# Causal masking of the diagonal score blocks and the score and value-product schedule in the attention phase

A Trainium2 kernel in raw Bass, reviewed for correctness before it was run.

## The reference

~~~python
import numpy as np
import jax
import jax.numpy as jnp
def _softmax(x, axis=-1):
    return jax.nn.softmax(x, axis=axis)
def _gelu(x):
    return jax.nn.gelu(x, approximate=True)
def _silu(x):
    return jax.nn.silu(x)
def _sigmoid(x):
    return jax.nn.sigmoid(x)
def _layernorm(x, axis=-1, eps=1e-05):
    m = jnp.mean(x, axis=axis, keepdims=True)
    v = jnp.var(x, axis=axis, keepdims=True)
    return (x - m) / jnp.sqrt(v + eps)
def _scatter_add(tgt, idx, src, axis=0):
    return tgt.at[idx].add(src)
def _segment_sum(src, seg, n):
    return jax.ops.segment_sum(src, seg, n)
kernel_name = 'mk_prb_d1_jaxref_r4_d58d8e'
def setup_inputs(seed: int=0):
    np.random.seed(seed)
    _w = jnp.asarray
    def _L0_attn_setup():
        import jax, jax.numpy as jnp
        import numpy as np
        D_MODEL = 256
        N_HEADS = 16
        D_HEAD = D_MODEL // N_HEADS
        SEQ = 1024
        BATCH = 1
        key = jax.random.key(seed)
        kx, kq, kk, kv, ko = jax.random.split(key, 5)
        scale = (1.0 / D_MODEL) ** 0.5
        return {'x': jax.random.normal(kx, (BATCH, SEQ, D_MODEL), dtype=jnp.float32), 'W_Q': jax.random.normal(kq, (D_MODEL, D_MODEL), dtype=jnp.float32) * scale, 'W_K': jax.random.normal(kk, (D_MODEL, D_MODEL), dtype=jnp.float32) * scale, 'W_V': jax.random.normal(kv, (D_MODEL, D_MODEL), dtype=jnp.float32) * scale, 'W_o': jax.random.normal(ko, (D_MODEL, D_MODEL), dtype=jnp.float32) * scale}
    _L0_attn_in = _L0_attn_setup()
    def _L0_ffn_setup():
        import jax, jax.numpy as jnp
        import numpy as np
        E = 16
        F_C = 2.0
        D = 256
        I = 4 * D
        IS = 2 * D
        B, S = (4, 256)
        key = jax.random.key(seed)
        ks = jax.random.split(key, 8)
        w = 0.02
        return {'hidden_states': jax.random.normal(ks[0], (B, S, D), dtype=jnp.float32), 'gate_w': jax.random.normal(ks[1], (E, D), dtype=jnp.float32) * w, 'Wg': jax.random.normal(ks[2], (E, I, D), dtype=jnp.float32) * w, 'Wu': jax.random.normal(ks[3], (E, I, D), dtype=jnp.float32) * w, 'Wd': jax.random.normal(ks[4], (E, D, I), dtype=jnp.float32) * w, 'Sg': jax.random.normal(ks[5], (IS, D), dtype=jnp.float32) * w, 'Su': jax.random.normal(ks[6], (IS, D), dtype=jnp.float32) * w, 'Sd': jax.random.normal(ks[7], (D, IS), dtype=jnp.float32) * w}
    _L0_ffn_in = _L0_ffn_setup()
    _d = {'L0_attn_x': _L0_attn_in['x'], 'L0_attn_W_Q': _L0_attn_in['W_Q'], 'L0_attn_W_K': _L0_attn_in['W_K'], 'L0_attn_W_V': _L0_attn_in['W_V'], 'L0_attn_W_o': _L0_attn_in['W_o'], 'L0_ffn_gate_w': _L0_ffn_in['gate_w'], 'L0_ffn_Wg': _L0_ffn_in['Wg'], 'L0_ffn_Wu': _L0_ffn_in['Wu'], 'L0_ffn_Wd': _L0_ffn_in['Wd'], 'L0_ffn_Sg': _L0_ffn_in['Sg'], 'L0_ffn_Su': _L0_ffn_in['Su'], 'L0_ffn_Sd': _L0_ffn_in['Sd']}
    _x0 = _d['L0_attn_x']
    _d['L0_attn_x'] = jax.random.normal(jax.random.fold_in(jax.random.key(seed), 1), (1, 4096, 256), dtype=_x0.dtype)
    del _x0
    return _d
def reference(L0_attn_x, L0_attn_W_Q, L0_attn_W_K, L0_attn_W_V, L0_attn_W_o, L0_ffn_gate_w, L0_ffn_Wg, L0_ffn_Wu, L0_ffn_Wd, L0_ffn_Sg, L0_ffn_Su, L0_ffn_Sd):
    def _L0_attn_ref(x, W_Q, W_K, W_V, W_o):
        import jax, jax.numpy as jnp
        import numpy as np
        D_MODEL = 256
        N_HEADS = 16
        D_HEAD = D_MODEL // N_HEADS
        SEQ = 1024
        BATCH = 1
        B, S, _ = x.shape
        def heads(w):
            return (x @ w).reshape(B, S, N_HEADS, D_HEAD).transpose(0, 2, 1, 3)
        Q, K, V = (heads(W_Q), heads(W_K), heads(W_V))
        scores = jnp.einsum('bhqd,bhkd->bhqk', Q, K) / D_HEAD ** 0.5
        causal = jnp.triu(jnp.full((S, S), -jnp.inf, dtype=scores.dtype), k=1)
        scores = scores + causal
        probs = jax.nn.softmax(scores, axis=-1)
        out = jnp.einsum('bhqk,bhkd->bhqd', probs, V)
        out = out.transpose(0, 2, 1, 3).reshape(B, S, D_MODEL)
        return out @ W_o
    def _L0_ffn_ref(hidden_states, gate_w, Wg, Wu, Wd, Sg, Su, Sd):
        import jax, jax.numpy as jnp
        import numpy as np
        E = 16
        F_C = 2.0
        D = 256
        I = 4 * D
        IS = 2 * D
        B, S = (4, 256)
        b, s, d = hidden_states.shape
        T = b * s
        C = int(T * F_C / E)
        flat_x = hidden_states.reshape(T, d)
        logits = flat_x @ gate_w.T
        scores = jax.nn.softmax(logits, axis=-1).T
        topk_weight, topk_idx = jax.lax.top_k(scores, C)
        xg = flat_x[topk_idx]
        g = jnp.einsum('ecd,eid->eci', xg, Wg)
        u = jnp.einsum('ecd,eid->eci', xg, Wu)
        h = jax.nn.gelu(g, approximate=False) * u
        eo = jnp.einsum('eci,edi->ecd', h, Wd)
        eo = eo * topk_weight[..., None]
        flat_out = jnp.zeros_like(flat_x).at[topk_idx.reshape(-1)].add(eo.reshape(-1, d))
        out = flat_out.reshape(b, s, d)
        sg = hidden_states @ Sg.T
        su = hidden_states @ Su.T
        shared = jax.nn.gelu(sg, approximate=False) * su @ Sd.T
        return out + shared
    x = L0_attn_x
    xn = _layernorm(x, axis=-1)
    x = x + _L0_attn_ref(xn, L0_attn_W_Q, L0_attn_W_K, L0_attn_W_V, L0_attn_W_o) + _L0_ffn_ref(xn, L0_ffn_gate_w, L0_ffn_Wg, L0_ffn_Wu, L0_ffn_Wd, L0_ffn_Sg, L0_ffn_Su, L0_ffn_Sd)
    return x
_drawn_inputs = setup_inputs
def setup_inputs(seed=0):
    import zlib
    import numpy as np
    out = dict(_drawn_inputs(seed))
    spreads = {}
    factors = {'L0_ffn_gate_w': 8.0,
     'L0_ffn_Wg': 8.0,
     'L0_ffn_Wu': 8.0,
     'L0_ffn_Wd': 8.0,
     'L0_attn_W_Q': 8.0,
     'L0_attn_W_K': 8.0,
     'L0_attn_W_V': 8.0,
     'L0_attn_W_o': 8.0,
     'L0_ffn_Sg': 8.0,
     'L0_ffn_Su': 8.0,
     'L0_ffn_Sd': 8.0}
    for name, (base, spread) in spreads.items():
        noise = np.random.default_rng([zlib.crc32(name.encode()), seed]).standard_normal(out[name].shape)
        drawn = base * np.exp(spread * noise) if base else spread * noise
        out[name] = jnp.asarray(drawn.astype(out[name].dtype))
    for name, factor in factors.items():
        out[name] = (out[name] * factor).astype(out[name].dtype)
    return out
~~~

## The kernel before

This version produced NaN or inf:

~~~text
NonfiniteError: dt.float32@a_ps0_set:[[512, 128], [1, 512]]_acted has 43 nonfinite elements, 0.06561279296875%
~~~

Parts that the change does not touch are left out, as marked.

~~~python
import concourse.bass as bass
from concourse import mybir
from contextlib import ExitStack
F32 = mybir.dt.float32
F32R = mybir.dt.float32r
BF16 = mybir.dt.bfloat16
I32 = mybir.dt.int32
U32 = mybir.dt.uint32
ACT = mybir.ActivationFunctionType
ALU = mybir.AluOpType
AX = mybir.AxisListType
P = 128
T = 4096
D = 256
DC = D // P
H = 16
DH = D // H
E = 16
CAP = 2 * T // E
IE = 4 * D
IS = 2 * D
NT = T // P
GT = 512
NG = T // GT
TG = GT // P
VW = 32
HG = 4
NHG = H // HG
TERMS = [(0, 0), (0, 1), (1, 0)]
KR = len(TERMS) * DH
KM = KR + 2
HALF = P // 2
TW = D + E
NEG = -1e30
EPS = 1e-5
class Core:
    def __init__(self, nc, ctx):
        self.nc, self.ctx = nc, ctx
    def sb(self, name, shape, dt=F32):
        return self.ctx.enter_context(self.nc.sbuf_tensor(name, shape, dt))
    def bank(self, name, dt=F32, n=1):
        return self.ctx.enter_context(self.nc.psum_tensor(name, [P, 512 * n], dt))
    def sem(self, name):
        return self.ctx.enter_context(self.nc.semaphore(name))
# ... lines 45 to 57 left out
def constants(nc, k):
# ... lines 59 to 66 left out
    with nc.Block() as block:
        @block.gpsimd
        def _(eng):
            fills = [(k.identf, 0.0), (k.onesf, 1.0), (k.onesb, 1.0), (k.before, 1.0)]
            fills += [(b, 0.0) for b in (*k.half, *k.maskqk, *k.maskkq)]
            for buf, v in fills:
                eng.memset(buf[:, :], v).then_inc(s, 1)
            eng.wait_ge(s, len(fills))
            for buf, op, base, ch, st, fill in [
                (k.identf, ALU.not_equal, 0, 1, -1, 1.0),
                (k.before, ALU.is_gt, 0, -1, 1, 0.0),
            ]:
                eng.affine_select(out=buf[:, :], in_=buf[:, :], pattern=[[st, P]], compare_op=op, fill=fill,
                                  base=base, channel_multiplier=ch).then_inc(s, 1)
            for i in range(2):
                rows = slice(i * HALF, (i + 1) * HALF)
                eng.wait_ge(s, len(fills) + 2 + 6 * i)
                for n in range(2):
                    for buf, op, ch, st, fill in [
# ... lines 86 to 88 left out
                    ]:
                        eng.affine_select(out=buf[rows, :], in_=buf[rows, :], pattern=[[st, P]], compare_op=op,
                                          fill=fill, base=ch * n * HALF, channel_multiplier=ch).then_inc(s, 1)
def project(nc, k, x, wq, wk, wv, gate, shared):
    ctx = ExitStack()
    c = Core(nc, ctx)
    with ctx:
        X = [c.sb(f"p_x{s}", [P, TG, D]) for s in range(2)]
        XN = [c.sb(f"p_xn{s}", [P, TG, D]) for s in range(2)]
        XS = [c.sb(f"p_xs{s}", [P, DC, GT]) for s in range(2)]
        WQK = c.sb("p_wqk", [P, 2, DC, D])
        WVG = c.sb("p_wvg", [P, DC, D + E])
        VP = [c.sb(f"p_v{s}", [P, TG, H, VW]) for s in range(2)]
        PTS = [c.sb(f"p_parts{s}", [P, 4, 2, GT], F32R) for s in range(2)]
        ST = c.sb("p_st", [P, TG, 6])
        MV = c.sb("p_mv", [P, TG, 2])
        VE = c.sb("p_ve", [P, TG])
        SD = c.sb("p_sd", [P, TG])
        Y0 = c.sb("p_y0", [P, TG])
        Y1 = c.sb("p_y1", [P, TG])
        RS = c.sb("p_rs", [P, TG])
# ... lines 110 to 126 left out
        with nc.Block() as block:
            @block.sync
            def _(eng):
# ... lines 130 to 166 left out
                eng.wait_ge(k.soft.s_dq, 16)
                eng.wait_ge(s_shd, 16 * len(shared))
                for s in range(2):
                    eng.wait_ge(s_tab[s], 16 * (NG // 2))
# ... lines 171 to 174 left out
            def _(eng):
# ... lines 176 to 181 left out
                NORM = TG + 1 + 5
# ... lines 183 to 316 left out
class Scores:
# ... lines 318 to 336 left out
    def gpsimd(self, eng):
        k = self.k
        eng.iota(k.IOTA[:, :], [[1, 32]], base=0, channel_multiplier=0, allow_small_or_imprecise_dtypes=True)
        eng.iota(k.PCOL[:, :], [[1, 1]], base=0, channel_multiplier=1, allow_small_or_imprecise_dtypes=True)
        eng.iota(k.TROW[:, :], [[P, NT]], base=0, channel_multiplier=0, allow_small_or_imprecise_dtypes=True)
        eng.memset(k.ZB[:, :], 0.0)
        eng.memset(k.RUN[:, :, :], 1.0).then_inc(self.s_io, 1)
# ... lines 344 to 348 left out
    def sync(self, eng):
        eng.wait_ge(self.s_st, 1)
        eng.dma_start(self.k.table.rearrange("(t p) w -> p t w", p=P)[:, :, D:TW],
                      self.ST[:, :, :]).then_inc(self.s_dq, 16)
    def vector(self, eng):
# ... lines 354 to 362 left out
        ch(eng.tensor_tensor(SC[:, :, :], SC[:, :, :], wide, ALU.mult))
        eng.tensor_copy(ST[:, :, :], by_t).then_inc(self.s_st, 1)
        ch(eng.memset(k.TH[:, :], 0))
        ch(eng.memset(k.BIT[:, :], 1 << 30))
        count(eng, k, ch)
def count(eng, k, step):
    step(eng.tensor_tensor(k.CAND[:, :], k.TH[:, :], k.BIT[:, :], ALU.bitwise_or))
    step(eng.tensor_tensor(k.GE[:, :, :], k.SC[:, :, :],
                           k.CAND[:, :, None].bitcast(F32).to_broadcast([P, E, NT]), ALU.is_ge))
    eng.tensor_reduce(k.CN[:, :], k.GE[:, :, :], AX.X, ALU.add).then_inc(k.s_cn, 1)
    step(eng.tensor_scalar(k.BIT[:, :], k.BIT[:, :], 1, None, ALU.logical_shift_right))
# ... lines 374 to 388 left out
class Lists:
# ... lines 390 to 434 left out
    def slots_pe(self, eng, banks, acc):
        k, flat = self.k, lambda b: b[:, :, :].rearrange("p e t -> p (e t)")
        for n, (ps, w, m) in enumerate(zip(banks, (k.onesb, k.before) * 2, (self.ABV,) * 2 + (self.EQU,) * 2)):
            eng.wait_ge(self.s_msk, n // 2 + 1)
            last = eng.matmul(ps[:, :], w[:, :], flat(m), start=True, stop=True)
        last.then_inc(self.s_pre, 1)
        eng.matmul(acc[:, :], k.ZB[:, 0:P], k.ZB[:, :], start=True, stop=False, skip_group_check=True)
    def rows_dve(self, eng, t, s):
        k = self.k
# ... lines 444 to 452 left out
    def rows_pe(self, eng, t, s, acc):
        eng.wait_ge(self.s_oh, t + 1)
        for q in range(E // 4):
            last = eng.matmul(acc[:, q * P:(q + 1) * P],
                              self.OHI[s][:, 4 * q:4 * q + 4, :, :].rearrange("p e a b -> p (e a b)"),
                              self.OLO[s][:, 4 * q:4 * q + 4, :].rearrange("p e l -> p (e l)"),
                              start=False, stop=False, skip_group_check=True)
        last.then_inc(self.s_ohf, 1)
    def finish_pe(self, eng, acc, out):
        k = self.k
        eng.matmul(acc[:, :], k.ZB[:, 0:P], k.ZB[:, :], start=False, stop=True,
                   skip_group_check=True).then_inc(self.s_acc, 1)
        eng.wait_ge(self.s_idf, 1)
        v = self.IDF[:, :].rearrange("p (q m) -> p q m", m=P)
# ... lines 467 to 484 left out
def attend(nc, k, shared):
    ctx = ExitStack()
    c = Core(nc, ctx)
    NQ = T // GT
    NB = TG
    NKB = T // P
    BANKS, HEADS, SLOTS, PBUF = 4, 3, 7, 3
    TILES = [(g, j) for g in range(NHG) for j in (range(NQ) if g % 2 == 0 else range(NQ - 1, -1, -1))]
    LAST = len(TILES) - 1
    BLOCKS = [NB * (j + 1) for _, j in TILES]
    START = [sum(BLOCKS[:t]) for t in range(len(TILES) + 1)]
    ALL = START[-1]
    BLOCK = [(t, b) for t in range(len(TILES)) for b in range(BLOCKS[t])]
    with ctx:
        KT = [c.sb(f"a_k{n}", [HALF + KM, 2, T], F32R) for n in range(2)]
        QT = [c.sb(f"a_q{n}", [HALF + KM, 2, GT], F32R) for n in range(SLOTS)]
        V = [c.sb(f"a_v{n}", [P, NKB, HG * VW]) for n in range(2)]
        PR = [c.sb(f"a_p{n}", [P, HG, GT]) for n in range(PBUF)]
        MP = [c.sb(f"a_mp{n}", [P, HG * NB, NQ]) for n in range(2)]
        NM = [c.sb(f"a_nm{n}", [P, HG * NB]) for n in range(2)]
        NMX = [c.sb(f"a_nb{n}", [HG * NB, 2, P], F32R) for n in range(2)]
        OT = [c.sb(f"a_ot{n}", [P, GT]) for n in range(2)]
        RD = [c.sb(f"a_rd{n}", [P, NB, HG]) for n in range(2)]
        AN = [c.sb(f"a_an{n}", [P, NB, HG * DH]) for n in range(2)]
        pM = [c.bank(f"a_pm{n}") for n in range(BANKS)]
        pS = [c.bank(f"a_ps{n}") for n in range(HEADS)]
        pO = c.bank("a_po")
        s_kv = [[c.sem(f"a_kv{p}{n}") for n in range(NQ)] for p in range(2)]
        s_q = [c.sem(f"a_sq{n}") for n in range(SLOTS)]
        s_nq = [c.sem(f"a_nq{n}") for n in range(SLOTS)]
        s_one, s_mb, s_mf, s_nm, s_sp = (c.sem(f"a_{n}") for n in ("one", "mb", "mf", "snm", "sp"))
        s_st, s_ex, s_sel, s_pv, s_ev, s_rd = (c.sem(f"a_{n}") for n in ("st", "ex", "sel", "pv", "ev", "srd"))
        s_as = [c.sem(f"a_as{n}") for n in range(2)]
        s_ws, s_wh, s_wl = (c.sem(f"a_{n}") for n in ("sws", "wh", "wl"))
        soft = k.soft
        SPAN = 5
        BITS = 32
        CHUNK = 3 * P
        def columns(t, r, kc):
            return GT if kc < TILES[t][1] else (r + 1) * P
        def units(t):
            out = []
            for kc in range(TILES[t][1] + 1):
                for r in range(NB):
                    both = 2 * columns(t, r, kc) <= GT
                    out += [("unit", t, heads, r, kc, i) for heads in ([(0, 1)] if both else [(0,), (1,)]) for i in range(2)]
            return out
        UNITS = [units(t) for t in range(LAST + 1)]
        def skipped(blk):
            t, b = BLOCK[blk]
            return max(0, b - NB * TILES[t][1]) * P
        def diagonal(blk):
            t, b = BLOCK[blk]
            return b >= NB * TILES[t][1]
        def cost(u):
            if u[0] == "unit":
                return len(u[2]) * columns(u[1], u[3], u[4]) + 62
            return {"max": 700, "out": 900, "bit": 2000}[u[0]]
        def windows():
            todo = []
            for blk in range(ALL):
                both = 2 * (GT - skipped(blk)) <= GT
                todo.append([("score", blk, heads, i) for heads in ([(0, 1)] if both else [(0,), (1,)]) for i in range(2)])
            out, issued, blk, pv, col = [], {}, 0, 0, skipped(0)
            while pv < ALL:
                items, pieces, room = [], [], CHUNK
                while blk < ALL and len(items) < HEADS and (blk < pv + PBUF):
                    items.append((blk, len(todo[blk]) - 1))
                    todo[blk].pop()
                    if not todo[blk]:
                        issued[blk] = len(out)
                        blk += 1
                short = blk < ALL and len(items) < HEADS
                while pv < ALL and pv in issued and (room > 0 or short):
                    if issued[pv] + 1 + diagonal(pv) > len(out) and not short and blk < ALL:
                        break
                    end = min(GT, col + max(room, P) // P * P)
                    pieces.append((pv, col, end))
                    room -= end - col
                    col = end
                    if col == GT:
                        tile = BLOCK[pv][0]
                        pv += 1
                        short = False
                        if pv < ALL:
                            col = skipped(pv)
                            if BLOCK[pv][0] != tile:
                                break
                out.append((items, pieces))
            return out
        WINDOWS = windows()
        BEGIN = {BLOCK[blk][0]: n for n, (items, _) in reversed(list(enumerate(WINDOWS))) for blk, _ in items}
        OVER = {BLOCK[blk][0]: n for n, (_, pieces) in enumerate(WINDOWS) for blk, _, end in pieces}
        def plan():
            n = len(WINDOWS)
            others = [[] for _ in range(n)]
            for t in range(LAST):
                others[OVER[t] + 1].append(("out", t))
            for b in range(BITS):
                others[BEGIN[LAST] - 5 * (BITS - b)].append(("bit", b))
            length = [100 + sum(60 + GT - skipped(blk) for blk, _ in items) / 2 + sum(2 * (y - x) for _, x, y in pieces)
                      for items, pieces in WINDOWS]
            at = [sum(length[:w]) for w in range(n + 1)]
            due = [BEGIN[t] - SPAN for t in range(LAST + 1)]
            first = [u for t in range(LAST + 1) if due[t] <= 0 for u in UNITS[t] + [("max", t)]]
            rest = [u for t in range(LAST + 1) if due[t] > 0 for u in UNITS[t] + [("max", t)]]
            goals = []
            for t in range(LAST + 1):
                if due[t] > 0:
                    done = sum(cost(u) for u in rest if u[1] <= t) + sum(cost(u) for ls in others[:due[t]] for u in ls)
                    goals.append((at[due[t]], done))
            lists, done, owed = [], 0, 0
            for w in range(n):
                rate = max([(y - done) / (x - at[w]) for x, y in goals if x > at[w]], default=0)
                room = rate * length[w] - sum(cost(u) for u in others[w])
                done += sum(cost(u) for u in others[w])
                lists.append([])
                while rest and room >= cost(rest[0]) / 2:
                    t = rest[0][1]
                    if t >= SLOTS and w < BEGIN[t - SLOTS + 1] + 5:
                        break
                    room -= cost(rest[0])
# ... lines 607 to 609 left out
                for u in lists[w]:
                    assert u[0] != "max" or w < due[u[1]], (u, w)
            assert not rest
            return first, lists
        FIRST, LISTS = plan()
        def stream():
            out, tile = [], 0
            left = {blk: [(heads, i) for heads in ([(0, 1)] if 2 * (GT - skipped(blk)) <= GT else [(0,), (1,)])
                          for i in range(2)] for blk in range(ALL)}
            for (items, pieces), ls in zip(WINDOWS, LISTS):
                us, row = [u for u in ls if u[0] == "unit"], []
                for blk, _ in items:
                    want = 1 - us[0][5] if us else 1 - tile
                    h = next((h for h in left[blk] if h[1] == want), left[blk][0])
                    left[blk].remove(h)
                    row.append(("score", blk, *h))
                    tile = h[1]
                    if us:
                        u = next((u for u in us if u[5] != tile), us[0])
                        us.remove(u)
                        row.append(u)
                        tile = u[5]
                row += us
                row += [("piece", *piece) for piece in pieces]
                row += [u for u in ls if u[0] != "unit"]
                out.append(row)
            return out
        STREAM = stream()
        TAIL = [("out", LAST)]
        USES = FIRST + [u for row in STREAM for u in row if u[0] not in ("score", "piece")] + TAIL
        AT = {u: n for n, u in enumerate(USES)}
        IN = {u: w for w, row in enumerate(STREAM) for u in row}
        SCORES = [u for row in STREAM for u in row if u[0] == "score"]
        NTH = {u: n for n, u in enumerate(SCORES)}
        SCORED = [max(n for u, n in NTH.items() if u[1] == blk) + 1 for blk in range(ALL)]
        DIAG = [sum(diagonal(q) for q in range(blk + 1)) for blk in range(ALL)]
        FINAL = {t: max(n for n, u in enumerate(USES) if u[0] == "unit" and u[1] == t) for t in range(LAST + 1)}
        qv = k.qkd.rearrange("w t (a i d) n -> w t i d a n", i=2, d=DH)
        vv = k.vd.rearrange("(b p) w -> p b w", p=P)
        av = k.attn.rearrange("(b p) w -> p b w", p=P)
        KV = 16 * (2 * len(TERMS) + 1)
        QS = 16 * 2 * len(TERMS)
        MS = 16 * 2 * 2
        with nc.Block() as block:
            @block.sync
            def _(eng):
                def fetch_q(t):
                    g, j = TILES[t]
                    for n, (tq, _) in enumerate(TERMS):
                        for i in range(2):
                            row = i * HALF + n * DH
                            eng.dma_start(QT[t % SLOTS][row:row + DH, :, :].bitcast(F32),
                                          qv[0, tq, i, :, 2 * g:2 * g + 2, j * GT:(j + 1) * GT]
                                          ).then_inc(s_q[t % SLOTS], 16)
                def fetch_kv(g, n):
                    for m, (_, tk) in enumerate(TERMS):
                        for i in range(2):
                            row = i * HALF + m * DH
                            eng.dma_start(KT[g % 2][row:row + DH, :, n * GT:(n + 1) * GT].bitcast(F32),
                                          qv[1, tk, i, :, 2 * g:2 * g + 2, n * GT:(n + 1) * GT]
                                          ).then_inc(s_kv[g % 2][n], 16)
                    eng.dma_start(V[g % 2][:, n * NB:(n + 1) * NB, :],
                                  vv[:, n * NB:(n + 1) * NB, g * HG * VW:(g + 1) * HG * VW]
                                  ).then_inc(s_kv[g % 2][n], 16)
                def store_rows(t):
                    g, j = TILES[t]
                    eng.wait_ge(s_mf, BANKS + AT["out", t] + 1)
                    eng.dma_start(av[:, j * NB:(j + 1) * NB, g * HG * DH:(g + 1) * HG * DH],
                                  AN[t % 2][:, :, :]).then_inc(s_as[t % 2], 16)
                def store_max(t):
                    eng.wait_ge(s_mf, BANKS + AT["max", t] + 1)
                    for n in range(2):
                        for i in range(2):
                            row = i * HALF + KR + n
                            eng.dma_start(QT[t % SLOTS][row:row + 1, :, :].bitcast(F32).rearrange("o a n -> o (a n)"),
                                          NMX[t % 2][i * 2 * NB:(i + 1) * 2 * NB, n, :].bitcast(F32)
                                          ).then_inc(s_nq[t % SLOTS], 16)
                for n in range(NQ):
                    if n < SLOTS:
                        fetch_q(n)
                    eng.wait_ge(s_one, 2 * n + 2)
                    fetch_kv(0, n)
                for t in range(LAST + 1):
                    if ("max", t) not in IN:
                        store_max(t)
                for n, w in enumerate(shared):
# ... lines 696 to 698 left out
                for n in range(NQ):
                    fetch_kv(1, n)
                for w in range(len(WINDOWS)):
                    for t in range(LAST + 1):
                        if SLOTS <= t and w == BEGIN[t - SLOTS + 1] + 1:
                            eng.wait_ge(s_st, SCORED[START[t - SLOTS + 1] - 1])
                            fetch_q(t)
                        if IN.get(("max", t)) == w - 1:
# ... lines 707 to 709 left out
                    for g in range(2, NHG):
                        n = w - OVER[(g - 1) * NQ - 1] - 5
                        if 0 <= n < NQ:
                            eng.wait_ge(s_pv, START[(g - 1) * NQ])
                            fetch_kv(g, n)
                store_rows(LAST)
                for t in range(2):
                    eng.wait_ge(s_as[t], 16 * (LAST + 1) // 2)
                for t in range(LAST + 1 - SLOTS, LAST + 1):
                    eng.wait_ge(s_q[t % SLOTS], QS * (t // SLOTS + 1))
                    eng.wait_ge(s_nq[t % SLOTS], MS * (t // SLOTS + 1))
                for p in range(2):
                    for n in range(NQ):
                        eng.wait_ge(s_kv[p][n], KV * NHG // 2)
            @block.gpsimd
            def _(eng):
                for p in range(2):
                    for n in range(NQ):
                        for i in range(2):
                            eng.memset(KT[p][i * HALF + 2 * DH:i * HALF + KM, :, n * GT:(n + 1) * GT].bitcast(F32),
                                       1.0).then_inc(s_one, 1)
                            eng.wait_ge(s_one, 2 * (p * NQ + n) + i + 1)
                soft.gpsimd(eng)
                eng.wait_ge(s_ws, 16 * len(shared))
                for n in range(len(shared)):
                    eng.tensor_copy(k.WSH[n][:, :, 0, :], k.WSH[n][:, :, 1, :].bitcast(F32)).then_inc(s_wh, 1)
                    eng.wait_ge(s_wh, n + 1)
                    eng.tensor_tensor(k.WSH[n][:, :, 1, :], k.WSH[n][:, :, 1, :].bitcast(F32),
                                      k.WSH[n][:, :, 0, :].bitcast(F32), ALU.subtract).then_inc(s_wl, 1)
                    eng.wait_ge(s_wl, n + 1)
                for blk in range(ALL):
                    if diagonal(blk):
                        off, pr = skipped(blk), PR[blk % PBUF]
                        eng.wait_ge(s_ex, SCORED[blk])
                        eng.affine_select(out=pr[:, :, off:off + P], in_=pr[:, :, off:off + P], pattern=[[0, HG], [1, P]],
                                          compare_op=ALU.is_ge, fill=0.0, base=0, channel_multiplier=-1).then_inc(s_sel, 1)
            @block.vector
            def _(eng):
                def unit(u, ps):
                    _, t, heads, r, kc, i = u
                    w, mp = columns(t, r, kc), MP[t % 2][:, :, :].rearrange("p (i a r) n -> p i a r n", i=2, r=NB)
                    eng.tensor_reduce(mp[:, i, heads[0]:heads[-1] + 1, r, kc],
                                      ps[:, 0:len(heads) * w].rearrange("p (a n) -> p a n", n=w),
                                      AX.X, ALU.max).then_inc(s_mf, 1)
                    if AT[u] == FINAL[t]:
                        eng.wait_ge(s_mf, BANKS + AT[u] + 1)
                        eng.tensor_reduce(NM[t % 2][:, :], MP[t % 2][:, :, 0:TILES[t][1] + 1], AX.X, ALU.max,
                                          negate=True).then_inc(s_nm, 1)
                def maxima(t, ps):
                    nb = NMX[t % 2]
                    if t > 1:
                        eng.wait_ge(s_nq[(t - 2) % SLOTS], MS * ((t - 2) // SLOTS + 1))
                    eng.tensor_copy(nb[:, 0, :], ps[0:HG * NB, 0:P]).then_inc(s_sp, 1)
                    eng.wait_ge(s_sp, t + 1)
                    eng.tensor_tensor(nb[:, 1, :], ps[0:HG * NB, 0:P], nb[:, 0, :].bitcast(F32),
                                      ALU.subtract).then_inc(s_mf, 1)
                def bit(n, ps):
                    eng.tensor_scalar(k.MK[:, :], ps[:, 0:E], CAP - 0.5, None, ALU.is_ge).then_inc(s_mf, 1)
                    eng.wait_ge(s_mf, BANKS + AT["bit", n] + 1)
                    step = Chain(eng, k.s_bis, 4, n)
# ... lines 770 to 772 left out
                def rows(t, ps):
                    v = ps[:, :].rearrange("p (b h w) -> p b h w", b=NB, w=VW)
                    if t > 1:
                        eng.wait_ge(s_as[t % 2], 16 * (t // 2))
                    eng.reciprocal(RD[t % 2][:, :, :], v[:, :, :, DH]).then_inc(s_rd, 1)
                    eng.wait_ge(s_rd, t + 1)
                    eng.tensor_tensor(AN[t % 2][:, :, :].rearrange("p b (h d) -> p b h d", h=HG), v[:, :, :, 0:DH],
                                      RD[t % 2][:, :, :, None].to_broadcast([P, NB, HG, DH]),
                                      ALU.mult).then_inc(s_mf, 1)
                for n, u in enumerate(USES):
# ... lines 783 to 793 left out
            def _(eng):
                def exps(u):
                    _, blk, heads, i = u
                    n, off = NTH[u], skipped(blk)
                    w = GT - off
                    if blk >= PBUF:
                        eng.wait_ge(s_pv, blk - PBUF + 1)
                    eng.wait_ge(s_st, n + 1)
                    pr = PR[blk % PBUF][:, :, :].rearrange("p (a i) n -> p i a n", i=2)
                    eng.activation(pr[:, i, heads[0]:heads[-1] + 1, off:GT],
                                   pS[n % HEADS][:, 0:len(heads) * w].rearrange("p (a n) -> p a n", n=w),
                                   ACT.Exp).then_inc(s_ex, 1)
                def rows(t):
                    eng.wait_ge(s_pv, START[t + 1])
                    eng.copy(OT[t % 2][:, :], pO[:, :]).then_inc(s_ev, 1)
                for w, row in enumerate(STREAM):
                    for u in row:
# ... lines 811 to 816 left out
            def _(eng):
                def unit(u, ps):
                    _, t, heads, r, kc, i = u
                    g, j = TILES[t]
                    if g < 2 and kc not in seen[t]:
                        eng.wait_ge(s_kv[g % 2][kc], KV * (g // 2 + 1))
                    if g > 1 and t % NQ == 0 and not seen[t]:
                        for n in range(NQ):
                            eng.wait_ge(s_kv[g % 2][n], KV * (g // 2 + 1))
                    if not seen[t]:
                        eng.wait_ge(s_q[t % SLOTS], QS * (t // SLOTS + 1))
                    seen[t].add(kc)
                    w = columns(t, r, kc)
                    tile, lo = slice(i * HALF, i * HALF + KR), slice(i * HALF, (i + 1) * HALF)
                    for n, a in enumerate(heads):
                        last = eng.matmul(ps[:, n * w:(n + 1) * w], QT[t % SLOTS][tile, a, r * P:(r + 1) * P],
                                          KT[g % 2][tile, a, kc * GT:kc * GT + w], start=True, stop=kc < j)
                        if kc == j:
                            for m in range(2):
                                last = eng.matmul(ps[:, n * w + w - P:n * w + w], k.half[m][lo, :], k.maskqk[m][lo, :],
                                                  start=False, stop=m == 1)
                    return last
                def maxima(t, ps):
                    eng.wait_ge(s_nm, t + 1)
                    return eng.transpose(ps[0:HG * NB, 0:P], NM[t % 2][:, :], k.identf[:, :])
                def bit(n, ps):
                    eng.wait_ge(k.s_cn, n + 1)
                    return eng.matmul(ps[:, 0:E], k.onesf[:, :], k.CN[:, :], start=True, stop=True)
                def rows(t, ps):
                    eng.wait_ge(s_ev, t + 1)
                    for r in range(NB):
                        last = eng.transpose(ps[:, r * P:(r + 1) * P], OT[t % 2][:, r * P:(r + 1) * P], k.identf[:, :])
# ... lines 849 to 853 left out
                        eng.wait_ge(s_mf, n + 1)
                    if u[0] == "unit":
                        last = unit(u, ps)
                    elif u[0] == "max":
                        last = maxima(u[1], ps)
                    elif u[0] == "bit":
                        last = bit(u[1], ps)
                    else:
                        last = rows(u[1], ps)
                    last.then_inc(s_mb, 1)
                def score(u):
                    _, blk, heads, i = u
                    t, b = BLOCK[blk]
                    n, off = NTH[u], skipped(blk)
                    ps, tile, w = pS[n % HEADS], slice(i * HALF, i * HALF + KM), GT - off
                    if b == 0 and u == next(s for s in SCORES if s[1] == blk):
                        eng.wait_ge(s_nq[t % SLOTS], MS * (t // SLOTS + 1))
                    if n >= HEADS:
                        eng.wait_ge(s_ex, n - HEADS + 1)
                    for m, a in enumerate(heads):
                        last = eng.matmul(ps[:, m * w:(m + 1) * w], KT[TILES[t][0] % 2][tile, a, b * P:(b + 1) * P],
                                          QT[t % SLOTS][tile, a, off:GT], start=True, stop=True)
                    last.then_inc(s_st, 1)
                def piece(blk, lo, hi):
                    t, b = BLOCK[blk]
                    eng.wait_ge(s_ex, SCORED[blk])
                    if diagonal(blk):
                        eng.wait_ge(s_sel, DIAG[blk])
                    if b == 0 and t:
                        eng.wait_ge(s_ev, t)
                    for h in range(HG):
                        last = eng.matmul(pO[h * VW:(h + 1) * VW, lo:hi], V[TILES[t][0] % 2][:, b, h * VW:(h + 1) * VW],
                                          PR[blk % PBUF][:, h, lo:hi], start=b == 0, stop=b == BLOCKS[t] - 1,
                                          skip_group_check=True)
                    if hi == GT:
                        last.then_inc(s_pv, 1)
                seen = [set() for _ in TILES]
                eng.sem_inc(s_mf, BANKS)
                for u in FIRST:
                    use(u)
                eng.wait_ge(s_one, 2 * NQ)
                for row in STREAM:
                    for u in row:
                        if u[0] == "score":
                            score(u)
                        elif u[0] == "piece":
                            piece(*u[1:])
                        else:
                            use(u)
                use(("out", LAST))
HIGH, LOW = 0, 1
PAIRS = [(HIGH, HIGH), (HIGH, LOW), (LOW, HIGH)]
def low(eng, parts, whole):
    return eng.tensor_tensor(parts[1], whole, parts[0].bitcast(F32), ALU.subtract)
def mix(nc, k, x, wo, sg, su, sd, out):
    ctx = ExitStack()
    c = Core(nc, ctx)
    IC = IS // P
    WG, WU, WD, WO = range(4)
    with ctx:
        W = k.WSH
        XP = [c.sb(f"m_xp{s}", [P, DC, 2, GT], F32R) for s in range(2)]
        X = [c.sb(f"m_x{s}", [P, TG, D]) for s in range(2)]
        XT = [c.sb(f"m_xt{s}", [P, DC, GT]) for s in range(2)]
        A = [c.sb(f"m_a{s}", [P, TG, D]) for s in range(2)]
        AT = c.sb("m_at", [P, DC, 2, GT], F32R)
        O = [c.sb(f"m_o{s}", [P, TG, D]) for s in range(2)]
        G = [c.sb(f"m_g{n}", [P, GT]) for n in range(2)]
        HF = [c.sb(f"m_hf{n}", [P, GT]) for n in range(2)]
        HP = [c.sb(f"m_hp{n}", [P, 2, GT], F32R) for n in range(4)]
# ... lines 924 to 939 left out
        with nc.Block() as block:
# ... lines 941 to 1022 left out
            def _(eng):
                def product(ps, lhs, rhs, terms, first=True, last=True):
                    n = [(d, a, b) for d in terms for a, b in PAIRS]
                    for q, (d, a, b) in enumerate(n):
                        ins = eng.matmul(ps, lhs(d, a), rhs(d, b), start=first and q == 0,
                                         stop=last and q == len(n) - 1, skip_group_check=True)
                    return ins
                def up(g, s, ic):
# ... lines 1031 to 1035 left out
                def rows(lhs, rhs, terms, first, last):
                    for t in range(TG):
                        ins = product(pO[t // 2][:, (t % 2) * D:(t % 2 + 1) * D],
                                      lambda d, a: lhs(d, a)[:, t * P:(t + 1) * P], rhs, terms,
                                      first and t % 2 == 0, last)
                    return ins
                eng.sem_inc(s_h, 2)
# ... lines 1043 to 1046 left out
                def group(i, s):
# ... lines 1048 to 1063 left out
                    for ic in range(IC):
# ... lines 1065 to 1067 left out
                        rows(lambda c_, a: HP[ic % 4][:, a, :], lambda c_, b: W[WD][:, ic, b, :], [ic],
                             False, ic == IC - 1).then_inc(s_dn, 1)
                        lists.rows_pe(eng, IC * g + ic, ic % 2, pI)
                with eng.Fori(0, NG // 2) as i:
# ... lines 1072 to 1074 left out
def experts(nc, k, wg, wu, wd, out):
    ctx = ExitStack()
    c = Core(nc, ctx)
    IC = IE // P
    AHEAD = 3
    with ctx:
        WGU = [c.sb(f"e_wgu{s}", [P, 2, DC, IE]) for s in range(2)]
        WD = [c.sb(f"e_wd{s}", [P, IC, D]) for s in range(2)]
        WGUP = c.sb("e_wgup", [P, IC, 2, 2 * DC, P], F32R)
        WDP = c.sb("e_wdp", [P, IC, 2, D], F32R)
        XG, s_g = k.tokens.XG, k.tokens.s_g
        XT = [c.sb(f"e_xt{s}", [P, DC, 2, GT], F32R) for s in range(2)]
        G = [c.sb(f"e_g{n}", [P, GT]) for n in range(2)]
        HF = [c.sb(f"e_hf{n}", [P, GT]) for n in range(2)]
        HP = [c.sb(f"e_hp{n}", [P, 2, GT], F32R) for n in range(4)]
        W4 = [c.sb(f"e_w{s}", [P, TG]) for s in range(2)]
        Y = [[c.sb(f"e_y{s}{t}", [P, D]) for t in range(TG)] for s in range(2)]
        IY = [c.sb(f"e_iy{s}", [P, TG], U32) for s in range(2)]
# ... lines 1093 to 1284 left out
def program(nc, x, wq, wk, wv, wo, gate, wg, wu, wd, sg, su, sd, out):
    with ExitStack() as ctx:
        k = Core(nc, ctx)
        k.table = nc.dram_tensor("gather_table", (T, TW), F32, kind="Internal").ap()
        k.qkd = nc.dram_tensor("qk_parts", (2, 2, D, T), F32, kind="Internal").ap()
        k.vd = nc.dram_tensor("v_padded", (T, H * VW), F32, kind="Internal").ap()
        k.attn = nc.dram_tensor("attention", (T, D), F32, kind="Internal").ap()
        k.xt = nc.dram_tensor("xn_t", (NG, P, DC * GT), F32, kind="Internal").ap()
        k.shared = [nc.dram_tensor(f"shared{n}", tuple(w.shape), F32, kind="Internal").ap()
                    for n, w in enumerate((sg, su, sd, wo))]
        k.idx = nc.dram_tensor("tokens_of_experts", (E, CAP), U32, kind="Internal").ap()
# ... lines 1296 to 1308 left out
def kernel(**inputs):
# ... lines 1310 to 1329 left out
    args = [nc.dram_tensor("in_" + n, a.shape, mybir.dt.from_np(a.dtype), kind="ExternalInput").ap()
            for n, a in laid.items()]
    out = nc.dram_tensor("out", (1, T, D), F32, kind="ExternalOutput").ap()
# ... lines 1333 to 1336 left out
~~~

## The change

The attention phase computes transposed scores per key block, takes the exponential into `PR`, and multiplies by the padded values into `pO`. The change applies the causal mask on the tensor engine: two accumulating matmuls of `k.half` and `k.maskkq` add a large negative number to the diagonal 128 columns before the exponential. This replaces the GpSimd `affine_select` that zeroed entries afterwards. With that step gone, `s_sel`, `DIAG` and the extra window of delay for diagonal blocks are dropped.

~~~diff
--- before.py
+++ after.py
@@ -512,9 +512,9 @@
         s_kv = [[c.sem(f"a_kv{p}{n}") for n in range(NQ)] for p in range(2)]
         s_q = [c.sem(f"a_sq{n}") for n in range(SLOTS)]
         s_nq = [c.sem(f"a_nq{n}") for n in range(SLOTS)]
         s_one, s_mb, s_mf, s_nm, s_sp = (c.sem(f"a_{n}") for n in ("one", "mb", "mf", "snm", "sp"))
-        s_st, s_ex, s_sel, s_pv, s_ev, s_rd = (c.sem(f"a_{n}") for n in ("st", "ex", "sel", "pv", "ev", "srd"))
+        s_st, s_ex, s_pv, s_ev, s_rd = (c.sem(f"a_{n}") for n in ("st", "ex", "pv", "ev", "srd"))
         s_as = [c.sem(f"a_as{n}") for n in range(2)]
         s_ws, s_wh, s_wl = (c.sem(f"a_{n}") for n in ("sws", "wh", "wl"))
         soft = k.soft
         SPAN = 5
@@ -555,9 +555,9 @@
                         issued[blk] = len(out)
                         blk += 1
                 short = blk < ALL and len(items) < HEADS
                 while pv < ALL and pv in issued and (room > 0 or short):
-                    if issued[pv] + 1 + diagonal(pv) > len(out) and not short and blk < ALL:
+                    if issued[pv] + 1 > len(out) and not short and blk < ALL:
                         break
                     end = min(GT, col + max(room, P) // P * P)
                     pieces.append((pv, col, end))
                     room -= end - col
@@ -641,9 +641,8 @@
         IN = {u: w for w, row in enumerate(STREAM) for u in row}
         SCORES = [u for row in STREAM for u in row if u[0] == "score"]
         NTH = {u: n for n, u in enumerate(SCORES)}
         SCORED = [max(n for u, n in NTH.items() if u[1] == blk) + 1 for blk in range(ALL)]
-        DIAG = [sum(diagonal(q) for q in range(blk + 1)) for blk in range(ALL)]
         FINAL = {t: max(n for n, u in enumerate(USES) if u[0] == "unit" and u[1] == t) for t in range(LAST + 1)}
         qv = k.qkd.rearrange("w t (a i d) n -> w t i d a n", i=2, d=DH)
         vv = k.vd.rearrange("(b p) w -> p b w", p=P)
         av = k.attn.rearrange("(b p) w -> p b w", p=P)
@@ -736,14 +735,8 @@
                     eng.wait_ge(s_wh, n + 1)
                     eng.tensor_tensor(k.WSH[n][:, :, 1, :], k.WSH[n][:, :, 1, :].bitcast(F32),
                                       k.WSH[n][:, :, 0, :].bitcast(F32), ALU.subtract).then_inc(s_wl, 1)
                     eng.wait_ge(s_wl, n + 1)
-                for blk in range(ALL):
-                    if diagonal(blk):
-                        off, pr = skipped(blk), PR[blk % PBUF]
-                        eng.wait_ge(s_ex, SCORED[blk])
-                        eng.affine_select(out=pr[:, :, off:off + P], in_=pr[:, :, off:off + P], pattern=[[0, HG], [1, P]],
-                                          compare_op=ALU.is_ge, fill=0.0, base=0, channel_multiplier=-1).then_inc(s_sel, 1)
             @block.vector
             def _(eng):
                 def unit(u, ps):
                     _, t, heads, r, kc, i = u
@@ -871,15 +864,18 @@
                     if n >= HEADS:
                         eng.wait_ge(s_ex, n - HEADS + 1)
                     for m, a in enumerate(heads):
                         last = eng.matmul(ps[:, m * w:(m + 1) * w], KT[TILES[t][0] % 2][tile, a, b * P:(b + 1) * P],
-                                          QT[t % SLOTS][tile, a, off:GT], start=True, stop=True)
+                                          QT[t % SLOTS][tile, a, off:GT], start=True, stop=not diagonal(blk))
+                        if diagonal(blk):
+                            for q in range(2):
+                                lo = slice(i * HALF, (i + 1) * HALF)
+                                last = eng.matmul(ps[:, m * w:m * w + P], k.half[q][lo, :], k.maskkq[q][lo, :],
+                                                  start=False, stop=q == 1)
                     last.then_inc(s_st, 1)
                 def piece(blk, lo, hi):
                     t, b = BLOCK[blk]
                     eng.wait_ge(s_ex, SCORED[blk])
-                    if diagonal(blk):
-                        eng.wait_ge(s_sel, DIAG[blk])
                     if b == 0 and t:
                         eng.wait_ge(s_ev, t)
                     for h in range(HG):
                         last = eng.matmul(pO[h * VW:(h + 1) * VW, lo:hi], V[TILES[t][0] % 2][:, b, h * VW:(h + 1) * VW],
~~~

## The check

The check is the build for the chip, then a run in the instruction-level simulator with its race detector on. The run must end, and the outputs must be finite and agree with the reference within bounds. The ways it can end:

A. it passes
B. a data race: two accesses to the same memory (SBUF, PSUM or DRAM) that nothing orders, a PSUM bank conflict among them
C. a semaphore race: a wait that different increments can meet, or an increment or clear that is not ordered with a wait and can change what the wait sees
D. deadlock or hang: instructions wait on each other for ever, whether the build finds the cycle, the simulator stops, or the run times out
E. NaN or inf turns up in an output or on the way
F. wrong values: finite, but they differ from the reference by more than the check allows
G. a read of memory that was never written or still holds another tile's data, or an access out of bounds
H. the build refuses the kernel: no space, an operand or instruction that the hardware rules do not allow, or a check of the builder such as low-precision accumulation
I. the chip stops the program with an error

## The review, before the run

**The earlier inf.** Row maxima come from masked units, so a future key could exceed the maximum by more than 88 and overflow `ACT.Exp`. Now about -1e30 is added first and the exponential gives 0. For block `b`, `off` is its offset inside the query tile, so `ps[:, m * w:m * w + P]` is the diagonal square. The visible `affine_select` arguments and the count of six per half fit a `maskkq` built beside `maskqk`. Closed.

**Score groups.** Each head finishes its score and both mask matmuls before the next head's `start=True` in that bank. Stopping on a sub-range copies `unit`, which already ran. Both matmuls use row tile `i * HALF`. Safe.

**Semaphores.** `s_st` rises on the last mask matmul. Bank reuse waits for `s_ex` at `n - HEADS + 1`. `piece` waits for `s_ex` at `SCORED[blk]`, and ScalarE follows the same stream order. `PR` reuse waits for `s_pv` at `blk - PBUF + 1`; the planner's `blk < pv + PBUF` puts that piece in an earlier window. Nothing else waits on `s_sel`. No cycle found.

**Planner.** The asserts in `plan` see slightly earlier pieces. Goals are recomputed from the new windows, so a build failure is unlikely.

**`pO` accumulation, the least trusted place.** `piece` uses `start=b == 0` for every column range of block 0. With `CHUNK = 3 * P`, tracing `windows()` gives:
- Window 0 issues three scores of block 0.
- Window 1 issues its last score and two scores of block 1. The piece is held because 2 > 1.
- Window 2 emits piece `(0, 0, 384)`, and room reaches 0.
- Window 3 is short of scores. It emits `(0, 384, 512)` and then `(1, 128, 384)`.

Block 0 is therefore split, and both parts carry `start=True` on the same quadrant of the same bank. The Trainium skill's PSUM page says such a start clears the written-bits of the whole 2 KiB bank in that quadrant, leaving the data. The second start clears the bits of columns 0 to 383. Piece `(1, 128, 384)` has `start=False`, finds clear bits and overwrites, so block 0's sums for queries 128 to 383 are lost.

Later tiles split too: block 4 becomes `(4, 0, 384)` and `(4, 384, 512)`, then `(5, 0, 256)` overwrites. `skip_group_check=True` silences any group check. A start limited to `b == 0 and lo == 0` would be right. `mix` relies on the bank-wide clear with `first and t % 2 == 0`: its odd half never gets a start, so element-only clearing would break it.

**Effect.** The denominator is the ones column at `DH` of the same accumulation. Weights scaled by 8 give scores with a standard deviation near 64. For query 128, only key 128 remains of the 129 visible keys. The maximum over 129 keys is about 160, so exp(self - max) is often below exp(-88), zero or subnormal. `eng.reciprocal(RD[t % 2][:, :, :], v[:, :, :, DH])` then gives inf, and across 16 heads this is almost certain. The first symptom is a nonfinite reciprocal or product on tile 0, before any comparison with the reference.

**What could close this.** A simulator that clears only the written columns, or only from the output's address onward, would make the split harmless in attention. The first reading breaks `mix`; the second contradicts the skill page. The earlier version stopped at an exponential on `a_ps0`, most likely in the first block, so it gives no evidence that this accumulation ever ran correctly.

**Other points.** `pO` reuse across tiles waits for `s_ev`. Matmuls for the four heads lie in separate quadrants. Q and K arrivals are waited for by `unit` through `s_q` and `s_kv`, and by `score` through `s_nq`. No new uninitialised read appears.

Chances: A 31%, B 3%, C 1%, D 2%, E 52%, F 7%, G 2%, H 2%, I 0%.

Forecast: E.

## The result

The version produced NaN or inf.

~~~text
NonfiniteError: a_rd0 has 672 nonfinite elements, 2.05078125%
~~~

## The repair

A later version passed the same check. Against the failing version:

~~~diff
--- before.py
+++ after.py
@@ -873,19 +873,19 @@
                                                   start=False, stop=q == 1)
                     last.then_inc(s_st, 1)
                 def piece(blk, lo, hi):
                     t, b = BLOCK[blk]
                     eng.wait_ge(s_ex, SCORED[blk])
                     if b == 0 and t:
                         eng.wait_ge(s_ev, t)
                     for h in range(HG):
                         last = eng.matmul(pO[h * VW:(h + 1) * VW, lo:hi], V[TILES[t][0] % 2][:, b, h * VW:(h + 1) * VW],
-                                          PR[blk % PBUF][:, h, lo:hi], start=b == 0, stop=b == BLOCKS[t] - 1,
+                                          PR[blk % PBUF][:, h, lo:hi], start=b == lo == 0, stop=b == BLOCKS[t] - 1,
                                           skip_group_check=True)
                     if hi == GT:
                         last.then_inc(s_pv, 1)
                 seen = [set() for _ in TILES]
                 eng.sem_inc(s_mf, BANKS)
                 for u in FIRST:
                     use(u)
                 eng.wait_ge(s_one, 2 * NQ)
                 for row in STREAM:
~~~

## Why

The fault is in `piece`: `start=b == 0`. It sets the start flag on every column range of a tile's first block, and `windows()` cuts that block in two. The diff leaves this line alone.

With `CHUNK = 3 * P`, the first tile's pieces begin in this order:
- Window 2 gives `(0, 0, 384)`.
- Window 3 gives `(0, 384, 512)`, then `(1, 128, 384)`.
- Window 4 gives `(1, 384, 512)` and `(2, 256, 512)`.

Each head writes its own quadrant of the single bank `pO`, so the two parts of block 0 share a zero region. The Trainium skill's PSUM page says a start clears the written-bits of the whole bank in the quadrants written and leaves the data. The second part therefore clears the bits of columns 0 to 383.

Piece `(1, 128, 384)` has no start, finds clear bits and overwrites. Block 0's sums vanish for queries 128 to 383. Queries 0 to 127 receive only block 0 and keep it. Queries 384 to 511 had their bits set by the second part and add correctly.

The denominator is column `DH` of the same accumulation, so it loses the same keys. Query 128 is left with one key of 129, query 129 with two of 130. Scores spread with a standard deviation near 64, so the lost keys often hold the maximum, and what remains can be zero or too small to invert. `eng.reciprocal(RD[t % 2][:, :, :], v[:, :, :, DH])` then gives inf.

The message fits. 672 at 2.05078125% means 32768 elements, which is 128 × 4 × 4 × 16: the shape of `RD` broadcast to `[P, NB, HG, DH]` in the product that follows. 672 / 16 is 42 distinct reciprocals out of 2048. If each remaining key has about a 0.88 chance of lying more than 88 below the row maximum, roughly 7 queries per head fail, or about 30 over four heads. That is the same order as 42.

The repair is one expression: `start=b == lo == 0`, which holds only when `b` and `lo` are both 0. Every tile's block 0 has `skipped` equal to 0, so each tile gets exactly one start per head. It clears the whole bank in that quadrant. The part from 384 then finds clear bits and overwrites what the bank held, and all later pieces add. This cures the fault rather than silencing the check, and the version with it passed.

The mask matmuls and the removal of `s_sel`, `DIAG` and the window of delay did not cause the fault, and the repair touches none of them. Under the old delay, window 3 already gave `(0, 0, 384)` and `(0, 384, 512)`, because `short` stayed true. So the earlier version held the same fault but stopped first at the nonfinite value on `a_ps0`. The mask change let the run get past that point.

The message does not name the tile. `a_rd0` means an even one, and tile 0 is the first. It is also the likeliest: the next even tile with `j` equal to 0 is tile 16, and the even tiles between keep many more keys after losing block 0. Whether the denominators were exact zeros or subnormals is not shown.

## On a chip

Yes: the PSUM page of the Trainium skill reports, as measured on trn2, that a start clears the bits of the whole bank in the quadrants it writes and that a later matmul without one overwrites there, with no error raised. A chip would lose block 0's share of the affected queries in the same way, most likely giving nonfinite values for some queries and wrong finite values for others. No chip run of this kernel is shown.

## The review in hindsight

The review was right, in both cause and letter. The deciding step was to trace `windows()` with real numbers until block 0 came out as two pieces, and then to ask what the second `start=b == 0` does to the bank: "The second start clears the bits of columns 0 to 383." It followed that through the ones column to the reciprocals in `RD`, which the message names.

One loose step is that "across 16 heads this is almost certain" leads straight to a forecast for tile 0. `RD` is `[P, NB, HG]` with `HG = 4`, so tile 0 covers four heads; the 16 heads are reached only over the four tiles with `j` equal to 0. The forecast for tile 0 survives because query 128 is not alone: the next several queries are also left with few keys.

The review also traced only the new schedule. The same trace with `diagonal(pv)` in the break condition shows block 0 already split before the change, so the fault is older than the diff. The review came close, saying the earlier version "gives no evidence that this accumulation ever ran correctly".

## What to carry to other kernels

When an accumulation into one PSUM bank is issued in column pieces, and a later piece starts before the earlier ones are finished, allow one start per bank and quadrant for the whole accumulation, on the first piece issued, and check that no other unfinished accumulation shares that bank and quadrant. A start on a later piece clears the bits of its neighbours, and the next matmul without a start overwrites them. Generate the real list of pieces for the first tile and check the flag on each one, above all where `skip_group_check=True` is set. When a change gets a run past an early failure, review the untouched code behind that point as code that has not yet been tested.
